# A change to a kernel

A Trainium2 kernel in raw Bass. Each change is traced through the code before it is run; then its result is given, and at the end why.

## The inputs

From the reference program:

~~~python
kernel_name = 'mk_early_fusion_d1_tok_img1024_r4_d7e3c1'
~~~

The reference program's inputs, by name, type and shape:

~~~text
x: float32 [32, 3, 96, 96]
txt: float32 [32, 77, 256]
L0_tok_W_lin: float32 [256, 768]
L0_tok_b_lin: float32 [256]
L0_tok_class_token: float32 [1, 1, 256]
L0_tok_position_embeddings: float32 [1, 37, 256]
L0_attn_Wq: float32 [256, 256]
L0_attn_Wk: float32 [256, 256]
L0_attn_Wv: float32 [256, 256]
L0_attn_Wo: float32 [256, 256]
L0_ffn_gate_w: float32 [8, 256]
L0_ffn_expert_w: float32 [8, 256, 256]
~~~

## The kernel

This version passes the check below. Parts that the changes do not touch are left out, as marked.

~~~python
from contextlib import ExitStack
import concourse.bass as bass
from concourse import mybir
F32 = mybir.dt.float32
F32R = mybir.dt.float32r
F16 = mybir.dt.float16
BF16 = mybir.dt.bfloat16
U32 = mybir.dt.uint32
ALU = mybir.AluOpType
ACT = mybir.ActivationFunctionType
AX_X = mybir.AxisListType.X
P = 128
D = 256
KD = D // P
B = 32
S = 114
# ... lines 17 to 22 left out
NE = 8
GB = 4
PAIRS = B // 2
NG = B // GB
NREST = B * (S - WIN)
RT = NREST // P
RLAST = NREST - RT * P
CH = NE * D // 512
TXT_WIN = WIN - NPATCH - 1
EPS = 1e-5
def fusion_kernel(nc, xT, wlinT, embT, txt_win, rest, rest_last, wqkvo, gateT, expT, consts,
                  out_win, out_rest, out_rest_last):
    ctx = ExitStack()
    with ctx:
# ... lines 37 to 59 left out
        rst = sb("rst", [P, (RT + 1) * D])
# ... lines 61 to 79 left out
        x2_hi = sb("x2_hi", [P, 3, KD, P], F32R)
# ... lines 81 to 88 left out
        ST1, STW = RT + 1, RT + 3
        NST = RT + 5
# ... lines 91 to 102 left out
        names = """d_const d_wlin0 d_wlin1 d_embc d_x d_txt0 d_txt d_rest0 d_rest d_attwqk d_attw d_gate d_exp0 d_exp1 d_out
            zeroed consts_ready patch_const
            attw_hi attw_lo gate_hi gate_lo exp_hi exp_lo_a exp_lo_b
            emb_done emb_added hT_done win_added
            bn1 mv1 rstd1_ve rstd1_pow rstd1 norm1_ready x1T_done x1_hi_done x1_lo_done
            q_done q_taken k_done k_taken v_done v1_taken vr_ready v2_ready v3_ready
            score_done max_done exp_done inv_done
            pT_done pT_hi_done pT_lo_done pv_done attn_ready cT_done cT_hi_done cT_lo_done
            wo_done res_done bnw mvw rstdw_ve rstdw_pow rstdw
            rest_pad bnr mvr rstdr_ve rstdr_pow rstdr
            norm2_ready x2T_done x2_hi_done x2_lo_done
            logit_done top_val logit_taken index_done ex_done gi_done gd_done g0_done g1_done gm_done gs_done
            weights_ready chunk_done chunk_part chunk_used"""
        m = {n: sem(n) for n in names.split()}
        def wait(eng, name, value):
            if not (isinstance(value, int) and value <= 0):
                eng.wait_ge(m[name], value)
        def wait_apart(eng, name, value):
            if not isinstance(value, int):
                eng.wait_ge(m["consts_ready"], 1)
            wait(eng, name, value)
        def win_at(t):
            return win[:, bass.ds(t * D, D)]
        def rst_at(r):
            return rst[:, bass.ds(r * D, D)]
        def tile_no(s, slot):
# ... lines 129 to 149 stand in the diff
            sp.dma_start(xg[:], xT[0]).then_inc(m["d_x"], 16)
            for c in range(KD):
                sp.dma_start(wlin[:, :, P * c:P * (c + 1)],
                             wlinT[:, :, P * c:P * (c + 1)]).then_inc(m[f"d_wlin{c}"], 16)
            sp.wait_ge(m["zeroed"], 1)
            for cols, name in ((slice(0, 2 * D), "d_txt0"), (slice(2 * D, PAIRS * D), "d_txt")):
                for b in range(2):
                    sp.dma_start(win[WIN * b + NPATCH + 1:WIN * (b + 1), cols],
                                 txt_win[b, :, cols]).then_inc(m[name], 16)
                if name == "d_txt0":
# ... lines 160 to 166 stand in the diff
                sp.dma_start(xg[:], xT[s + 2] if isinstance(s, int) else
                             xT[bass.ds(s + 2, 1)].squeeze(0)).then_inc(m["d_x"], 16)
            def store_rest(x, r):
                wait(sp, "chunk_used", CH * (x + 1))
                sp.dma_start(out_rest[:, bass.ds(r * D, D)], rst_at(r)).then_inc(m["d_out"], 16)
            def store_win(x, t):
                wait(sp, "chunk_used", CH * (x + 1))
                sp.dma_start(out_win[:, bass.ds(t * D, D)], win_at(t)).then_inc(m["d_out"], 16)
            wait(sp, "emb_done", 1)
            sp.dma_start(xg[:], xT[1]).then_inc(m["d_x"], 16)
            def superstep(s):
                if not (is_at(s, NG - 2) or is_at(s, NG - 1) or is_at(s, NG)):
                    load_patches(s)
                store_rest(tile_no(s, 0), rest_of(s))
                for n in (1, 2):
                    if first(s):
                        store_rest(tile_no(s, n), 1 + n)
                    else:
                        store_win(tile_no(s, n), 2 * s - 3 + n)
            store_rest(0, 0)
            superstep(0)
            with sp.Fori(1, NG - 2) as s:
                superstep(s)
            for s in (NG - 2, NG - 1, NG):
                superstep(s)
            wait(sp, "chunk_used", CH * (tile_no(NG + 1, 0) + 1))
            sp.dma_start(out_rest_last, rst[0:RLAST, RT * D:(RT + 1) * D]).then_inc(m["d_out"], 16)
            sp.wait_ge(m["d_out"], 16 * (PAIRS + RT + 1))
        @block.gpsimd
        def _(pool):
# ... lines 197 to 199 left out
            pool.memset(eps_col[:, 1:2], -0.5)
            pool.memset(eps_col[:, 3:4], -1.0)
            pool.memset(eps_col[:, 2:3], 1.0).then_inc(m["consts_ready"], 1)
            pool.wait_ge(m["consts_ready"], 1)
            def inverse_deviation(kind, n, c):
                wait(pool, {"rstd1": "mv1", "rstdw": "mvw"}[kind], n + 1)
                pool.tensor_tensor(ve[:, c:c + 1], mv[:, c, 1:2], eps_col[:, 0:1],
                                   ALU.add).then_inc(m[kind + "_ve"], 1)
                wait(pool, kind + "_ve", n + 1)
                pool.tensor_tensor(rstd[:, c:c + 1], ve[:, c:c + 1], eps_col[:, 1:2],
                                   ALU.pow).then_inc(m[kind + "_pow"], 1)
# ... lines 211 to 217 stand in the diff
                pool.wait_ge(m["mvr"], r1)
                pool.tensor_tensor(ve[:, r], mv[:, r, 1], column(0), ALU.add).then_inc(m["rstdr_ve"], 1)
                pool.tensor_tensor(negm[:, r], mv[:, r, 0], column(3), ALU.mult).then_inc(m["rstdr_ve"], 1)
                pool.wait_ge(m["rstdr_ve"], 2 * (n + 1))
                pool.tensor_tensor(rstd[:, r], ve[:, r], column(1), ALU.pow).then_inc(m["rstdr_pow"], 1)
                pool.wait_ge(m["rstdr_pow"], n + 1)
                pool.tensor_tensor(shift[:, r], negm[:, r], rstd[:, r], ALU.mult).then_inc(m["rstdr"], 1)
            def gate(x, slot):
                e, den, w0, w1 = (wexp[:, slot, n:n + 1] for n in range(4))
                wait(pool, "ex_done", x + 1)
                pool.tensor_tensor(den, e, eps_col[:, 2:3], ALU.add).then_inc(m["gd_done"], 1)
# ... lines 229 to 238 left out
                                       ALU.is_equal, ALU.mult).then_inc(m["gm_done"], 1)
                wait(pool, "gm_done", 2 * (x + 1))
                pool.tensor_tensor(wfull[:, slot], wsel[:, slot, 0], wsel[:, slot, 1],
                                   ALU.add).then_inc(m["weights_ready"], 1)
            def last_v_part(g, before, count):
                wait(pool, before, count)
                wait(pool, "v2_ready", 2 * (g + 1))
                wait(pool, "vr_ready", 2 * (g + 1))
                for b in range(2):
                    h = slice(WIN * b, WIN * (b + 1))
                    pool.tensor_tensor(v_bd[2][h, :, b], v_rest[h], v_bd[1][h, :, b],
# ... lines 250 to 256 stand in the diff
            for n in range(2, 4):
                c = slice(n * 512, (n + 1) * 512)
                pool.tensor_tensor(e_lo[:, 1, c], e_raw[:, 1, c], e_hi[:, 1, c].bitcast(F32),
# ... lines 260 to 289 stand in the diff
                return act.activation(out, in_, ACT.Copy, **kw)
            def normalise(out, src, n):
                return act.activation(out, src, ACT.Identity, scale=rstd[:, bass.ds(n, 1)],
                                      bias=shift[:, bass.ds(n, 1)])
            def norm1(g, j):
                wait(act, "rstd1", 2 * g + j + 1)
                normalise(norm_1[:, j], win_at(2 * g + j), ST1 + j).then_inc(m["norm1_ready"], 1)
            def norm2_win(slot, t):
# ... lines 298 to 304 stand in the diff
                copy(x2_hi[:, slot, :], T_[:, :]).then_inc(m["x2_hi_done"], 1)
            def gate_exp(x, slot):
                wait(act, "top_val", x + 1)
                act.activation(wexp[:, slot, 0:1], top8[:, slot, 0:1], ACT.Exp, scale=-1.0,
                               bias=top8[:, slot, 1:2]).then_inc(m["ex_done"], 1)
            def softmax_exp(t, b):
                if b == 0:
                    wait(act, "max_done", t + 1)
                for c in range(8):
                    i = act.activation(prob[:, c, b], SP_[:, b, WIN * c:WIN * (c + 1)], ACT.Exp,
# ... lines 315 to 317 left out
            def prob_hi(t):
                wait(act, "pT_done", t + 1)
                copy(pT_hi[:].rearrange("p c q -> p (c q)"),
                     SP_[:].rearrange("p b n -> p (b n)")).then_inc(m["pT_hi_done"], 1)
            def context_hi(t):
                wait(act, "cT_done", t + 1)
                copy(cT_hi[:].rearrange("p h b q -> p b h q"),
                     U_[:, 0:D].rearrange("p (b h q) -> p b h q", b=2, h=2)).then_inc(m["cT_hi_done"], 1)
            def norm1_hi(g, j):
                wait(act, "x1T_done", 2 * g + j + 1)
                copy(x1_hi[:, :, P * j:P * (j + 1)], T_[:]).then_inc(m["x1_hi_done"], 1)
            def take_q(g):
                wait(act, "q_done", g + 1)
                if first(g):
                    act.wait_ge(m["patch_const"], 1)
                src = PR[:].rearrange("p (n q) -> p n q", q=WIN)
                for hs in range(2):
                    h = slice(WIN * hs, WIN * (hs + 1))
                    copy(q_bd[h].rearrange("p c b h q -> p (c b) h q")[:, :, hs], src[h],
                         scale=DH ** -0.5).then_inc(m["q_taken"], 1)
            def take_k(g):
                wait(act, "k_done", g + 1)
                src = PR[:].rearrange("p (n q) -> p n q", q=WIN)
                for hh in range(4):
                    copy(k_bd[:].rearrange("p c b h k -> p (c b) h k")[:, :, hh], src,
                         scale=head_mask[:, hh:hh + 1]).then_inc(m["k_taken"], 1)
            def take_v(g):
                wait(act, "v_done", g + 1)
                src = PR[:].rearrange("p (n d) -> p n d", d=32)
                for b in range(2):
                    h = slice(WIN * b, WIN * (b + 1))
                    copy(v_bd[0][h, :, b], src[h]).then_inc(m["v1_taken"], 1)
            def second_v_part(g):
                wait(act, "vr_ready", 2 * (g + 1))
                for b in range(2):
                    h = slice(WIN * b, WIN * (b + 1))
                    copy(v_bd[1][h, :, b], v_rest[h]).then_inc(m["v2_ready"], 1)
            norm2_rest(2, 0)
            norm2_rest(0, 1)
# ... lines 357 to 360 left out
            norm2_hi(0, 2)
# ... lines 362 to 366 left out
            norm1(0, 0)
            norm1(0, 1)
            norm1_hi(0, 0)
            norm1_hi(0, 1)
            act.wait_ge(m["d_exp0"], 16)
            copy(e_hi[:, 0], e_raw[:, 0]).then_inc(m["exp_hi"], 1)
            norm2_hi(1, 0)
            act.wait_ge(m["d_exp1"], 16)
            copy(e_hi[:, 1], e_raw[:, 1]).then_inc(m["exp_hi"], 1)
            take_q(0)
            gate_exp(0, 2)
            take_k(0)
            gate_exp(1, 0)
            norm2_rest(1, 2)
            take_v(0)
# ... lines 382 to 428 stand in the diff
                bn_sem, mv_sem = {"1": ("bn1", "mv1"), "w": ("bnw", "mvw"), "r": ("bnr", "mvr")}[kind]
# ... lines 430 to 435 stand in the diff
                                  x2_hi[:, slot, :].bitcast(F32), ALU.subtract).then_inc(m["x2_lo_done"], 1)
            def top_two(x, slot):
                wait(dve, "logit_done", x + 1)
                lg = logit[:, slot]
                dve.reduce_sum(lg, U_[:, 0:2 * NE].rearrange("p (e n) -> p e n", n=2),
                               AX_X).then_inc(m["logit_taken"], 1)
                wait_apart(dve, "logit_taken", x + 1)
                dve.max(top8[:, slot], lg).then_inc(m["top_val"], 1)
                wait_apart(dve, "top_val", x + 1)
                dve.max_index(topi[:, slot], top8[:, slot], lg).then_inc(m["index_done"], 1)
            def experts(x, slot, c, acc):
                if c == 0:
                    wait(dve, "weights_ready", x + 1)
                else:
                    wait(dve, "chunk_used", CH * x + c)
                wait(dve, "chunk_done", CH * x + c + 1)
                for n in range(2):
                    e = 2 * c + n
                    i = dve.scalar_tensor_tensor(out=acc, in0=XB[c % 2][:, D * n:D * (n + 1)],
                                                 scalar=wfull[:, slot, e:e + 1], in1=acc,
                                                 op0=ALU.mult, op1=ALU.add)
                    if n == 0:
                        i.then_inc(m["chunk_part"], 1)
                        wait(dve, "chunk_part", CH * x + c + 1)
                i.then_inc(m["chunk_used"], 1)
            def take_embedding(g):
                wait(dve, "emb_done", g + 1)
                src = PR[:, 0:KD * GB * NPATCH].rearrange("p (c b n) -> p c b n", c=KD, b=GB)
                dve.tensor_tensor(hT[:, :, :, 0:NPATCH], src,
                                  patch_add[:].unsqueeze(2).to_broadcast([P, KD, GB, NPATCH]),
                                  ALU.add).then_inc(m["emb_added"], 1)
            def add_window(g, j):
                t = 2 * g + j
                wait(dve, "hT_done", t + 1)
                dve.tensor_tensor(win_at(t), U_[:, 0:D], win_at(t), ALU.add).then_inc(m["win_added"], 1)
            def window_stats(g, j):
                t = 2 * g + j
                wait_apart(dve, "win_added", t + 1)
                stats("1", t, ST1 + j, win_at(t))
            def norm1_lo(g, j):
                wait(dve, "x1_hi_done", 2 * g + j + 1)
                c = slice(P * j, P * (j + 1))
                dve.tensor_tensor(x1_lo[:, :, c], T_[:], x1_hi[:, :, c].bitcast(F32),
                                  ALU.subtract).then_inc(m["x1_lo_done"], 1)
            def softmax_max(t):
                wait(dve, "score_done", t + 1)
                s = SP_[:].rearrange("p b (c k) -> p (b c) k", k=WIN)
                dve.tensor_reduce(neg_max[:].rearrange("p b c -> p (b c)"), s, AX_X, ALU.max,
                                  negate=True).then_inc(m["max_done"], 1)
            def softmax_inverse(t):
                wait(dve, "exp_done", t + 1)
                dve.reciprocal(sinv[:], ssum[:]).then_inc(m["inv_done"], 1)
            def prob_lo(t):
                wait(dve, "pT_hi_done", t + 1)
                dve.tensor_tensor(pT_lo[:].rearrange("p c q -> p (c q)"), SP_[:].rearrange("p b n -> p (b n)"),
                                  pT_hi[:].rearrange("p c q -> p (c q)"), ALU.subtract).then_inc(m["pT_lo_done"], 1)
            def take_context(t):
# ... lines 493 to 499 left out
            def context_lo(t):
                wait(dve, "cT_hi_done", t + 1)
                dve.tensor_tensor(cT_lo[:].rearrange("p h b q -> p b h q"),
                                  U_[:, 0:D].rearrange("p (b h q) -> p b h q", b=2, h=2),
                                  cT_hi[:].rearrange("p h b q -> p b h q").bitcast(F32),
                                  ALU.subtract).then_inc(m["cT_lo_done"], 1)
            def add_attention(s, j):
                t = 2 * s + j
                wait(dve, "wo_done", t + 1)
                dve.tensor_tensor(win_at(t), U_[:, 0:D], win_at(t), ALU.add).then_inc(m["res_done"], 1)
                wait_apart(dve, "res_done", t + 1)
                stats("w", t, STW + j, win_at(t))
            def v_minus_first(g):
                wait(dve, "v1_taken", 2 * (g + 1))
                src = PR[:].rearrange("p (n d) -> p n d", d=32)
                for b in range(2):
                    h = slice(WIN * b, WIN * (b + 1))
                    dve.tensor_tensor(v_rest[h], src[h], v_bd[0][h, :, b], ALU.subtract).then_inc(m["vr_ready"], 1)
            pad = slice(RLAST, P)
            dve.memset(rst[pad, RT * D:(RT + 1) * D], 0.0).then_inc(m["rest_pad"], 1)
            dve.memset(q_bd[:], 0.0)
            for n in range(3):
                dve.memset(v_bd[n][:], 0.0)
            dve.wait_ge(m["d_embc"], 16)
            for c in range(KD):
                dve.tensor_scalar(patch_add[:, c], emb_add[:, c, 1:NPATCH + 1],
                                  emb_add[:, c, NPATCH + 1:NPATCH + 2], None, ALU.add)
            dve.wait_ge(m["zeroed"], 2)
            dve.tensor_tensor(hT[:, :, :, NPATCH:NPATCH + 1],
                              emb_add[:, :, 0:1].unsqueeze(2).to_broadcast([P, KD, GB, 1]),
# ... lines 530 to 537 stand in the diff
            for j in range(2):
                add_window(0, j)
                window_stats(0, j)
            norm2_lo(0, 2)
            def split_weights(n):
                w = slice(2 * n, 2 * n + 2)
                dve.wait_ge(m["attw_hi"], n + 1)
                dve.tensor_tensor(w_lo[:, w].rearrange("p a b c -> p (a b c)"),
                                  w_raw[:, w].rearrange("p a b c -> p (a b c)"),
                                  w_hi[:, w].rearrange("p a b c -> p (a b c)").bitcast(F32),
# ... lines 548 to 552 left out
            for j in range(2):
                norm1_lo(0, j)
            split_weights(1)
            dve.wait_ge(m["exp_hi"], 1)
            dve.tensor_tensor(e_lo[:, 0], e_raw[:, 0], e_hi[:, 0].bitcast(F32),
                              ALU.subtract).then_inc(m["exp_lo_a"], 1)
            norm2_lo(1, 0)
            top_two(0, 2)
            dve.wait_ge(m["exp_hi"], 2)
            c = slice(0, 1024)
            dve.tensor_tensor(e_lo[:, 1, c], e_raw[:, 1, c], e_hi[:, 1, c].bitcast(F32),
# ... lines 564 to 651 stand in the diff
                n = 0
                for (lh, ll), (rh, rl) in terms:
                    for lhs, rhs in ((lh, rh), (lh, rl), (ll, rh)):
                        n += 1
                        i = pe.matmul(out, lhs, rhs, start=(n == 1), stop=(n == 3 * len(terms)))
                return i
            def transpose_norm2(x, slot):
                wait(pe, "norm2_ready", x + 1)
                for k in range(KD):
                    i = pe.transpose(T_[:, k], norm_2[:, slot, P * k:P * (k + 1)],
                                     ident[:])
                i.then_inc(m["x2T_done"], 1)
            def x2(slot, k):
                return x2_hi[:, slot, k], x2_lo[:, slot, k]
            def logits(x, slot):
                wait(pe, "x2_lo_done", x + 1)
                terms = [(part, k) for k in range(KD) for part in x2(slot, k)]
                for n, (part, k) in enumerate(terms):
                    i = pe.matmul(U_[:, 0:2 * NE], part, g_split[:, k].rearrange("p e n -> p (e n)"),
                                  start=(n == 0), stop=(n == len(terms) - 1))
                i.then_inc(m["logit_done"], 1)
            def experts(x, slot, c):
                wait(pe, "chunk_used", CH * x + c - 1)
                w = slice(512 * c, 512 * (c + 1))
                split_product(XB[c % 2][:], [(x2(slot, k), (e_hi[:, k, w], e_lo[:, k, w]))
                                                  for k in range(KD)]).then_inc(m["chunk_done"], 1)
            def embed(g):
                wait(pe, "d_x", 16 * (g + 1))
                for c in range(KD):
                    if is_at(g, 0):
# ... lines 682 to 686 left out
            def embed_back(g, j):
                wait(pe, "emb_added", g + 1)
                for c in range(KD):
                    i = pe.transpose(U_[:, P * c:P * (c + 1)],
                                     hT[:, c, 2 * j:2 * j + 2].rearrange("p b n -> p (b n)"), ident)
                i.then_inc(m["hT_done"], 1)
            def transpose_norm1(g, j):
                wait(pe, "norm1_ready", 2 * g + j + 1)
                for k in range(KD):
                    i = pe.transpose(T_[:, k], norm_1[:, j, P * k:P * (k + 1)], ident)
                i.then_inc(m["x1T_done"], 1)
            def w_pair(n, k, cols):
                return w_hi[:, n, k, cols], w_lo[:, n, k, cols]
            def project(g, n, name):
                for c in range(KD):
                    i = split_product(PR[:, 2 * P * c:2 * P * (c + 1)],
                                      [(w_pair(n, k, slice(P * c, P * (c + 1))), (x1_hi[:, k], x1_lo[:, k]))
                                       for k in range(KD)])
                i.then_inc(m[name], 1)
            def project_v(g):
# ... lines 707 to 712 left out
            def scores(s, j):
                t = 2 * s + j
                wait(pe, "q_taken", 2 * (s + 1))
                wait(pe, "k_taken", 4 * (s + 1))
# ... lines 717 to 723 left out
            def transpose_prob(t):
                wait(pe, "exp_done", t + 1)
                pt = SP_[:].rearrange("p b (c q) -> p (b c) q", q=P)
                for c in range(8):
                    i = pe.transpose(pt[:, c], prob[:, c].rearrange("p b k -> p (b k)"), ident)
                i.then_inc(m["pT_done"], 1)
            def values(s, j):
# ... lines 731 to 741 left out
            def transpose_context(t):
                wait(pe, "attn_ready", 2 * (t + 1))
                for b in range(2):
                    i = pe.transpose(U_[:, P * b:P * (b + 1)], attn[:, b].rearrange("p c d -> p (c d)"), ident)
                i.then_inc(m["cT_done"], 1)
            def project_out(t):
                wait(pe, "cT_lo_done", t + 1)
                split_product(U_[:, 0:D],
                              [((cT_hi[:, h].rearrange("p b q -> p (b q)"), cT_lo[:, h].rearrange("p b q -> p (b q)")),
                                w_pair(3, h, slice(0, D))) for h in range(2)]).then_inc(m["wo_done"], 1)
            embed(0)
            pe.wait_ge(m["d_const"], 16)
            transpose_norm2(0, 2)
            for j in range(2):
                wait(pe, "win_added", j)
                embed_back(0, j)
            wait(pe, "x2_lo_done", 1)
            transpose_norm1(0, 0)
            wait(pe, "x1_lo_done", 1)
            transpose_norm1(0, 1)
            wait(pe, "x1_lo_done", 2)
            transpose_norm2(1, 0)
            pe.wait_ge(m["attw_lo"], 1)
            project(0, 0, "q_done")
            pe.wait_ge(m["gate_lo"], 1)
            wait(pe, "win_added", 2)
            logits(0, 2)
            wait(pe, "logit_taken", 1)
            logits(1, 0)
            wait(pe, "q_taken", 2)
            project(0, 1, "k_done")
            pe.wait_ge(m["exp_lo_a"], 2)
            pe.wait_ge(m["exp_lo_b"], 2)
            experts(0, 2, 0)
            experts(0, 2, 1)
            wait(pe, "k_taken", 4)
            pe.wait_ge(m["attw_lo"], 2)
            project_v(0)
            experts(0, 2, 2)
            experts(0, 2, 3)
            def superstep(s):
# ... lines 783 to 795 stand in the diff
                else:
# ... lines 797 to 871 stand in the diff
    import concourse.bacc as bacc
    from concourse.bass_utils import run_bass_kernel_spmd
    def chunks(a):
        a = np.asarray(a)
        return np.ascontiguousarray(a.reshape(-1, P, a.shape[-1]).transpose(1, 0, 2))
    x, txt = np.asarray(x), np.asarray(txt)
    xT = x.reshape(NG, GB, 3, 6, 16, 6, 16).transpose(0, 2, 4, 6, 1, 3, 5).reshape(NG, KF, P, GB * NPATCH)
    pos = np.asarray(L0_tok_position_embeddings)[0]
    text_in = txt[:, :TXT_WIN].reshape(PAIRS, 2, TXT_WIN, D).transpose(1, 2, 0, 3).reshape(2, TXT_WIN, PAIRS * D)
    rest = txt[:, TXT_WIN:].reshape(NREST, D)
# ... lines 882 to 886 left out
    ins = {
# ... lines 888 to 892 left out
        "rest": np.ascontiguousarray(rest[:RT * P].reshape(RT, P, D).transpose(1, 0, 2).reshape(P, RT * D)),
        "rest_last": np.ascontiguousarray(rest[RT * P:]),
# ... lines 895 to 899 left out
    outs = {"out_win": (P, PAIRS * D), "out_rest": (P, RT * D), "out_rest_last": (RLAST, D)}
# ... lines 901 to 906 left out
    r = np.concatenate([got["out_rest"].reshape(P, RT, D).transpose(1, 0, 2).reshape(RT * P, D),
                        got["out_rest_last"]]).reshape(B, S - WIN, D)
    return np.concatenate([w[:, NPATCH:NPATCH + 1], w[:, :NPATCH], w[:, NPATCH + 1:], r], axis=1)
~~~

## The check

Each version is built for the chip and then run in the instruction-level simulator with its race detector on. The run must end, and the outputs must be finite and agree with the reference within bounds. A version can fail by a data race, a semaphore race, a deadlock, NaN or inf, wrong values, a read of memory that it has not written, or a refusal by the build. The simulator fills memory that was never written with NaN and refuses most reads of bytes that still belong to an earlier tile.

## Change 1, to the kernel above

~~~diff
--- before.py
+++ after.py
@@ -129,21 +129,20 @@
             return 3 * s + 1 + slot
         def rest_of(s):
             return 1 if is_at(s, 0) else s + 3
-        REST_A, REST_B = 2, 4
+        BATCH = (0, 2, 5, RT - 1, RT + 1)
         def is_at(s, n):
             return isinstance(s, int) and s == n
         def first(s):
             return is_at(s, 0)
-        def attends(s):
-            return not is_at(s, NG)
-        def prepares(s):
-            return not (is_at(s, NG) or is_at(s, NG - 1))
         def supersteps(eng, body):
             body(0)
             with eng.Fori(1, NG - 1) as s:
                 body(s)
-            body(NG - 1)
-            body(NG)
+        S7, S8 = NG - 1, NG
+        T0, T1 = 2 * S7, 2 * S7 + 1
+        X = [tile_no(S7, n) for n in range(3)]
+        Y = [tile_no(S8, n) for n in range(3)]
+        Z = tile_no(S8 + 1, 0)
         block = ctx.enter_context(nc.Block())
         @block.sync
         def _(sp):
@@ -160,7 +159,7 @@
                     sp.dma_start(w_raw[:, 2:4], wqkvo[:, 2:4]).then_inc(m["d_attw"], 16)
                     for k in range(KD):
                         sp.dma_start(e_raw[:, k], expT[:, k]).then_inc(m[f"d_exp{k}"], 16)
-                    sp.dma_start(rst[:, REST_A * D:RT * D], rest[:, REST_A * D:RT * D]).then_inc(m["d_rest"], 16)
+                    sp.dma_start(rst[:, BATCH[1] * D:RT * D], rest[:, BATCH[1] * D:RT * D]).then_inc(m["d_rest"], 16)
             sp.dma_start(rst[0:RLAST, RT * D:(RT + 1) * D], rest_last).then_inc(m["d_rest"], 16)
             def load_patches(s):
                 wait(sp, "emb_done", s + 2)
@@ -211,7 +210,8 @@
                 wait_apart(pool, kind + "_pow", n + 1)
                 pool.tensor_scalar(shift[:, c:c + 1], mv[:, c, 0:1], -1.0,
                                    rstd[:, c:c + 1], ALU.mult, ALU.mult).then_inc(m[kind], 1)
-            def inverse_deviation_rest(n, r0, r1):
+            def inverse_deviation_rest(n):
+                r0, r1 = BATCH[n], BATCH[n + 1]
                 r = slice(r0, r1)
                 def column(c):
                     return eps_col[:, c:c + 1].to_broadcast([P, r1 - r0])
@@ -250,7 +250,7 @@
                                        ALU.subtract).then_inc(m["v3_ready"], 1)
                     wait(pool, "v3_ready", 2 * g + b + 1)
             pool.wait_ge(m["d_const"], 16)
-            inverse_deviation_rest(0, 0, REST_A)
+            inverse_deviation_rest(0)
             inverse_deviation("rstd1", 0, ST1)
             inverse_deviation("rstd1", 1, ST1 + 1)
             pool.wait_ge(m["exp_hi"], 2)
@@ -260,30 +260,35 @@
                                    ALU.subtract).then_inc(m["exp_lo_b"], 1)
             gate(0, 2)
             gate(1, 0)
-            inverse_deviation_rest(1, REST_A, REST_B)
+            inverse_deviation_rest(1)
             pool.wait_ge(m["patch_const"], 1)
             last_v_part(0, "rstdr", 2)
             def superstep(s):
                 gate(tile_no(s, 1), 1)
-                if prepares(s):
-                    inverse_deviation("rstd1", 2 * (s + 1), ST1)
-                    inverse_deviation("rstd1", 2 * (s + 1) + 1, ST1 + 1)
-                if attends(s):
-                    inverse_deviation("rstdw", 2 * s, STW)
-                if first(s):
-                    inverse_deviation_rest(2, REST_B, RT + 1)
+                inverse_deviation("rstd1", 2 * (s + 1), ST1)
+                inverse_deviation("rstd1", 2 * (s + 1) + 1, ST1 + 1)
+                inverse_deviation("rstdw", 2 * s, STW)
                 gate(tile_no(s, 2), 2)
                 gate(tile_no(s + 1, 0), 0)
-                if attends(s):
-                    inverse_deviation("rstdw", 2 * s + 1, STW + 1)
-                if prepares(s):
-                    last_v_part(s + 1, "rstdw", 2 * s + 2)
+                inverse_deviation("rstdw", 2 * s + 1, STW + 1)
+                last_v_part(s + 1, "rstdw", 2 * s + 2)
+                if first(s):
+                    inverse_deviation_rest(2)
+                    inverse_deviation_rest(3)
             supersteps(pool, superstep)
+            gate(X[1], 1)
+            inverse_deviation("rstdw", T0, STW)
+            gate(X[2], 2)
+            gate(Y[0], 0)
+            inverse_deviation("rstdw", T1, STW + 1)
+            gate(Y[1], 1)
+            gate(Y[2], 2)
+            gate(Z, 0)
         @block.scalar
         def _(act):
             act.dma_start(const[:], consts).then_inc(m["d_const"], 16)
             act.dma_start(emb_add[:], embT).then_inc(m["d_embc"], 16)
-            act.dma_start(rst[:, 0:REST_A * D], rest[:, 0:REST_A * D]).then_inc(m["d_rest0"], 16)
+            act.dma_start(rst[:, 0:BATCH[1] * D], rest[:, 0:BATCH[1] * D]).then_inc(m["d_rest0"], 16)
             act.dma_start(w_raw[:, 0:2], wqkvo[:, 0:2]).then_inc(m["d_attwqk"], 16)
             act.dma_start(g_raw[:], gateT).then_inc(m["d_gate"], 16)
             def copy(out, in_, **kw):
@@ -298,7 +303,7 @@
                 wait(act, "rstdw", t + 1)
                 normalise(norm_2[:, slot], win_at(t), STW + slot - 1).then_inc(m["norm2_ready"], 1)
             def norm2_rest(slot, r):
-                wait(act, "rstdr", (1 if r < REST_A else 2 if r < REST_B else 3) if isinstance(r, int) else 3)
+                wait(act, "rstdr", sum(r >= n for n in BATCH[:-1]) if isinstance(r, int) else len(BATCH) - 1)
                 normalise(norm_2[:, slot], rst_at(r), r).then_inc(m["norm2_ready"], 1)
             def norm2_hi(x, slot):
                 wait(act, "x2T_done", x + 1)
@@ -382,47 +387,59 @@
             second_v_part(0)
             def superstep(s):
                 norm2_hi(tile_no(s, 1), 1)
-                if attends(s):
-                    softmax_exp(2 * s, 0)
-                    softmax_exp(2 * s, 1)
+                softmax_exp(2 * s, 0)
+                softmax_exp(2 * s, 1)
                 gate_exp(tile_no(s, 1), 1)
-                if attends(s):
-                    prob_hi(2 * s)
-                if prepares(s):
-                    norm1(s + 1, 0)
+                prob_hi(2 * s)
+                norm1(s + 1, 0)
                 if first(s):
                     norm2_rest(2, 3)
                 else:
                     norm2_win(2, 2 * s - 1)
-                if prepares(s):
-                    norm1(s + 1, 1)
-                    norm1_hi(s + 1, 0)
-                    norm1_hi(s + 1, 1)
-                if attends(s):
-                    softmax_exp(2 * s + 1, 0)
-                    context_hi(2 * s)
+                norm1(s + 1, 1)
+                norm1_hi(s + 1, 0)
+                norm1_hi(s + 1, 1)
+                softmax_exp(2 * s + 1, 0)
+                context_hi(2 * s)
                 norm2_hi(tile_no(s, 2), 2)
-                if attends(s):
-                    softmax_exp(2 * s + 1, 1)
-                if prepares(s):
-                    take_q(s + 1)
+                softmax_exp(2 * s + 1, 1)
+                take_q(s + 1)
                 norm2_rest(0, rest_of(s + 1))
-                if attends(s):
-                    prob_hi(2 * s + 1)
+                prob_hi(2 * s + 1)
                 gate_exp(tile_no(s, 2), 2)
-                if prepares(s):
-                    take_k(s + 1)
+                take_k(s + 1)
                 norm2_hi(tile_no(s + 1, 0), 0)
-                if attends(s):
-                    norm2_win(1, 2 * s)
-                if prepares(s):
-                    take_v(s + 1)
+                norm2_win(1, 2 * s)
+                take_v(s + 1)
                 gate_exp(tile_no(s + 1, 0), 0)
-                if attends(s):
-                    context_hi(2 * s + 1)
-                if prepares(s):
-                    second_v_part(s + 1)
+                context_hi(2 * s + 1)
+                second_v_part(s + 1)
             supersteps(act, superstep)
+            norm2_hi(X[1], 1)
+            softmax_exp(T0, 0)
+            softmax_exp(T0, 1)
+            gate_exp(X[1], 1)
+            prob_hi(T0)
+            norm2_win(2, T0 - 1)
+            softmax_exp(T1, 0)
+            context_hi(T0)
+            norm2_hi(X[2], 2)
+            softmax_exp(T1, 1)
+            norm2_rest(0, rest_of(S8))
+            prob_hi(T1)
+            gate_exp(X[2], 2)
+            norm2_hi(Y[0], 0)
+            norm2_win(1, T0)
+            gate_exp(Y[0], 0)
+            context_hi(T1)
+            norm2_hi(Y[1], 1)
+            norm2_win(2, T1)
+            gate_exp(Y[1], 1)
+            norm2_hi(Y[2], 2)
+            norm2_rest(0, RT)
+            gate_exp(Y[2], 2)
+            norm2_hi(Z, 0)
+            gate_exp(Z, 0)
         @block.vector
         def _(dve):
             def stats(kind, n, slot, src):
@@ -430,6 +447,9 @@
                 dve.bn_stats(bn[:, slot], src).then_inc(m[bn_sem], 1)
                 wait_apart(dve, bn_sem, n + 1)
                 dve.bn_aggr(mv[:, slot], bn[:, slot]).then_inc(m[mv_sem], 1)
+            def rest_stats(n):
+                for r in range(BATCH[n], BATCH[n + 1]):
+                    stats("r", r, r, rst_at(r))
             def norm2_lo(x, slot):
                 wait(dve, "x2_hi_done", x + 1)
                 dve.tensor_tensor(x2_lo[:, slot, :], T_[:, :],
@@ -530,8 +550,7 @@
                               emb_add[:, :, NPATCH + 2:].unsqueeze(2).to_broadcast([P, KD, GB, 1]),
                               ALU.add).then_inc(m["patch_const"], 1)
             dve.wait_ge(m["d_rest0"], 16)
-            for r in range(REST_A):
-                stats("r", r, r, rst_at(r))
+            rest_stats(0)
             dve.wait_ge(m["patch_const"], 1)
             take_embedding(0)
             dve.wait_ge(m["d_txt0"], 32)
@@ -564,88 +583,109 @@
                               ALU.subtract).then_inc(m["exp_lo_a"], 1)
             top_two(1, 0)
             dve.wait_ge(m["d_rest"], 32)
-            for r in range(REST_A, REST_B):
-                stats("r", r, r, rst_at(r))
+            dve.wait_ge(m["rest_pad"], 1)
+            rest_stats(1)
             experts(0, 2, 0, rst_at(0))
             experts(0, 2, 1, rst_at(0))
+            rest_stats(2)
             v_minus_first(0)
             experts(0, 2, 2, rst_at(0))
             experts(0, 2, 3, rst_at(0))
             dve.wait_ge(m["d_txt"], 32)
-            dve.wait_ge(m["rest_pad"], 1)
             def superstep(s):
                 x = [tile_no(s, n) for n in range(3)]
                 acc = [rst_at(rest_of(s))] + [rst_at(2 + n) if first(s) else win_at(2 * s - 2 + n)
                                               for n in range(2)]
-                if attends(s):
-                    softmax_max(2 * s)
+                softmax_max(2 * s)
                 norm2_lo(x[1], 1)
-                if prepares(s):
-                    take_embedding(s + 1)
+                take_embedding(s + 1)
                 experts(x[0], 0, 0, acc[0])
                 top_two(x[1], 1)
-                if prepares(s):
-                    add_window(s + 1, 0)
+                add_window(s + 1, 0)
                 experts(x[0], 0, 1, acc[0])
-                if prepares(s):
-                    window_stats(s + 1, 0)
+                window_stats(s + 1, 0)
                 experts(x[0], 0, 2, acc[0])
-                if prepares(s):
-                    add_window(s + 1, 1)
-                if attends(s):
-                    prob_lo(2 * s)
-                if prepares(s):
-                    window_stats(s + 1, 1)
-                if attends(s):
-                    softmax_inverse(2 * s)
+                add_window(s + 1, 1)
+                prob_lo(2 * s)
+                window_stats(s + 1, 1)
+                softmax_inverse(2 * s)
                 experts(x[0], 0, 3, acc[0])
                 experts(x[1], 1, 0, acc[1])
-                if attends(s):
-                    take_context(2 * s)
-                if prepares(s):
-                    norm1_lo(s + 1, 0)
-                if attends(s):
-                    softmax_max(2 * s + 1)
-                if prepares(s):
-                    norm1_lo(s + 1, 1)
+                take_context(2 * s)
+                norm1_lo(s + 1, 0)
+                softmax_max(2 * s + 1)
+                norm1_lo(s + 1, 1)
                 experts(x[1], 1, 1, acc[1])
-                if attends(s):
-                    context_lo(2 * s)
+                context_lo(2 * s)
                 norm2_lo(x[2], 2)
                 experts(x[1], 1, 2, acc[1])
-                if attends(s):
-                    add_attention(s, 0)
+                add_attention(s, 0)
                 experts(x[1], 1, 3, acc[1])
+                top_two(x[2], 2)
+                prob_lo(2 * s + 1)
+                softmax_inverse(2 * s + 1)
                 if first(s):
-                    for r in range(REST_B, RT + 1):
-                        stats("r", r, r, rst_at(r))
-                top_two(x[2], 2)
-                if attends(s):
-                    prob_lo(2 * s + 1)
-                    softmax_inverse(2 * s + 1)
+                    rest_stats(3)
                 experts(x[2], 2, 0, acc[2])
-                if prepares(s):
-                    norm2_lo(tile_no(s + 1, 0), 0)
-                    take_context(2 * s + 1)
-                    top_two(tile_no(s + 1, 0), 0)
-                    v_minus_first(s + 1)
-                    context_lo(2 * s + 1)
-                    experts(x[2], 2, 1, acc[2])
-                else:
-                    norm2_lo(tile_no(s + 1, 0), 0)
-                    experts(x[2], 2, 1, acc[2])
-                    if attends(s):
-                        take_context(2 * s + 1)
-                    top_two(tile_no(s + 1, 0), 0)
-                    if attends(s):
-                        context_lo(2 * s + 1)
+                norm2_lo(tile_no(s + 1, 0), 0)
+                take_context(2 * s + 1)
+                top_two(tile_no(s + 1, 0), 0)
+                v_minus_first(s + 1)
+                context_lo(2 * s + 1)
+                experts(x[2], 2, 1, acc[2])
                 experts(x[2], 2, 2, acc[2])
-                if attends(s):
-                    add_attention(s, 1)
+                add_attention(s, 1)
                 experts(x[2], 2, 3, acc[2])
             supersteps(dve, superstep)
+            acc = [rst_at(rest_of(S7)), win_at(T0 - 2), win_at(T0 - 1)]
+            softmax_max(T0)
+            norm2_lo(X[1], 1)
+            experts(X[0], 0, 0, acc[0])
+            top_two(X[1], 1)
+            for c in (1, 2, 3):
+                experts(X[0], 0, c, acc[0])
+            prob_lo(T0)
+            softmax_inverse(T0)
+            experts(X[1], 1, 0, acc[1])
+            experts(X[1], 1, 1, acc[1])
+            softmax_max(T1)
+            take_context(T0)
+            experts(X[1], 1, 2, acc[1])
+            context_lo(T0)
+            norm2_lo(X[2], 2)
+            experts(X[1], 1, 3, acc[1])
+            add_attention(S7, 0)
+            top_two(X[2], 2)
+            prob_lo(T1)
+            softmax_inverse(T1)
+            norm2_lo(Y[0], 0)
+            experts(X[2], 2, 0, acc[2])
+            take_context(T1)
+            top_two(Y[0], 0)
+            experts(X[2], 2, 1, acc[2])
+            experts(X[2], 2, 2, acc[2])
+            context_lo(T1)
+            experts(X[2], 2, 3, acc[2])
+            add_attention(S7, 1)
+            acc = [rst_at(rest_of(S8)), win_at(T0), win_at(T1)]
+            norm2_lo(Y[1], 1)
+            experts(Y[0], 0, 0, acc[0])
+            top_two(Y[1], 1)
+            experts(Y[0], 0, 1, acc[0])
+            norm2_lo(Y[2], 2)
+            experts(Y[0], 0, 2, acc[0])
+            top_two(Y[2], 2)
+            experts(Y[0], 0, 3, acc[0])
+            experts(Y[1], 1, 0, acc[1])
+            norm2_lo(Z, 0)
+            experts(Y[1], 1, 1, acc[1])
+            top_two(Z, 0)
+            experts(Y[1], 1, 2, acc[1])
+            experts(Y[1], 1, 3, acc[1])
             for c in range(CH):
-                experts(tile_no(NG + 1, 0), 0, c, rst_at(RT))
+                experts(Y[2], 2, c, acc[2])
+            for c in range(CH):
+                experts(Z, 0, c, rst_at(RT))
         @block.tensor
         def _(pe):
             def split_product(out, terms, count=None):
@@ -783,13 +823,11 @@
                 x = [tile_no(s, n) for n in range(3)]
                 nx = tile_no(s + 1, 0)
                 g = s + 1
-                if attends(s):
-                    scores(s, 0)
+                scores(s, 0)
                 wait(pe, "x2_lo_done", x[1])
                 transpose_norm2(x[1], 1)
-                if prepares(s):
-                    wait(pe, "vr_ready", 2 * g)
-                    embed(g)
+                wait(pe, "vr_ready", 2 * g)
+                embed(g)
                 experts(x[0], 0, 0)
                 if first(s):
                     wait(pe, "logit_taken", x[1])
@@ -797,75 +835,108 @@
                     wait(pe, "res_done", 2 * s)
                 logits(x[1], 1)
                 experts(x[0], 0, 1)
-                if prepares(s):
-                    wait(pe, "logit_taken", x[1] + 1)
-                    embed_back(g, 0)
+                wait(pe, "logit_taken", x[1] + 1)
+                embed_back(g, 0)
                 experts(x[0], 0, 2)
-                if prepares(s):
-                    wait(pe, "win_added", 2 * g + 1)
-                    embed_back(g, 1)
-                if attends(s):
-                    transpose_prob(2 * s)
+                wait(pe, "win_added", 2 * g + 1)
+                embed_back(g, 1)
+                transpose_prob(2 * s)
                 experts(x[0], 0, 3)
                 experts(x[1], 1, 0)
-                if attends(s):
-                    values(s, 0)
-                if prepares(s):
-                    wait(pe, "x2_lo_done", x[1] + 1)
-                    transpose_norm1(g, 0)
-                if attends(s):
-                    scores(s, 1)
-                if prepares(s):
-                    wait(pe, "x1_lo_done", 2 * g + 1)
-                    transpose_norm1(g, 1)
+                values(s, 0)
+                wait(pe, "x2_lo_done", x[1] + 1)
+                transpose_norm1(g, 0)
+                scores(s, 1)
+                wait(pe, "x1_lo_done", 2 * g + 1)
+                transpose_norm1(g, 1)
                 experts(x[1], 1, 1)
-                if attends(s):
-                    if prepares(s):
-                        wait(pe, "win_added", 2 * g + 2)
-                    else:
-                        wait(pe, "logit_taken", x[1] + 1)
-                    transpose_context(2 * s)
-                if prepares(s):
-                    wait(pe, "x1_lo_done", 2 * g + 2)
-                    project(g, 0, "q_done")
-                else:
-                    wait(pe, "x2_lo_done", x[2])
+                wait(pe, "win_added", 2 * g + 2)
+                transpose_context(2 * s)
+                wait(pe, "x1_lo_done", 2 * g + 2)
+                project(g, 0, "q_done")
                 transpose_norm2(x[2], 2)
                 experts(x[1], 1, 2)
-                if attends(s):
-                    project_out(2 * s)
+                project_out(2 * s)
                 experts(x[1], 1, 3)
-                if attends(s):
-                    wait(pe, "res_done", 2 * s + 1)
-                else:
-                    wait(pe, "logit_taken", x[1] + 1)
+                wait(pe, "res_done", 2 * s + 1)
                 logits(x[2], 2)
-                if attends(s):
-                    transpose_prob(2 * s + 1)
-                if prepares(s):
-                    wait(pe, "q_taken", 2 * (g + 1))
-                    project(g, 1, "k_done")
+                transpose_prob(2 * s + 1)
+                wait(pe, "q_taken", 2 * (g + 1))
+                project(g, 1, "k_done")
                 experts(x[2], 2, 0)
-                if attends(s):
-                    values(s, 1)
+                values(s, 1)
                 wait(pe, "x2_lo_done", nx)
                 transpose_norm2(nx, 0)
-                if prepares(s):
-                    wait(pe, "k_taken", 4 * (g + 1))
-                    project_v(g)
+                wait(pe, "k_taken", 4 * (g + 1))
+                project_v(g)
                 wait(pe, "logit_taken", nx)
                 logits(nx, 0)
                 experts(x[2], 2, 1)
-                if attends(s):
-                    wait(pe, "logit_taken", nx + 1)
-                    transpose_context(2 * s + 1)
+                wait(pe, "logit_taken", nx + 1)
+                transpose_context(2 * s + 1)
                 experts(x[2], 2, 2)
-                if attends(s):
-                    project_out(2 * s + 1)
+                project_out(2 * s + 1)
                 experts(x[2], 2, 3)
             supersteps(pe, superstep)
+            scores(S7, 0)
+            wait(pe, "x2_lo_done", X[1])
+            transpose_norm2(X[1], 1)
+            experts(X[0], 0, 0)
+            wait(pe, "res_done", T0)
+            logits(X[1], 1)
+            for c in (1, 2, 3):
+                experts(X[0], 0, c)
+            transpose_prob(T0)
+            experts(X[1], 1, 0)
+            experts(X[1], 1, 1)
+            scores(S7, 1)
+            values(S7, 0)
+            experts(X[1], 1, 2)
+            wait(pe, "logit_taken", X[2])
+            transpose_context(T0)
+            wait(pe, "x2_lo_done", X[2])
+            transpose_norm2(X[2], 2)
+            experts(X[1], 1, 3)
+            project_out(T0)
+            experts(X[2], 2, 0)
+            wait(pe, "res_done", T1)
+            logits(X[2], 2)
+            transpose_prob(T1)
+            experts(X[2], 2, 1)
+            wait(pe, "x2_lo_done", Y[0])
+            transpose_norm2(Y[0], 0)
+            values(S7, 1)
+            wait(pe, "logit_taken", Y[0])
+            logits(Y[0], 0)
+            experts(X[2], 2, 2)
+            wait(pe, "logit_taken", Y[1])
+            transpose_context(T1)
+            experts(X[2], 2, 3)
+            project_out(T1)
+            wait(pe, "x2_lo_done", Y[1])
+            transpose_norm2(Y[1], 1)
+            experts(Y[0], 0, 0)
+            wait(pe, "res_done", T1 + 1)
+            logits(Y[1], 1)
+            experts(Y[0], 0, 1)
+            wait(pe, "x2_lo_done", Y[2])
+            transpose_norm2(Y[2], 2)
+            experts(Y[0], 0, 2)
+            wait(pe, "logit_taken", Y[2])
+            logits(Y[2], 2)
+            experts(Y[0], 0, 3)
+            experts(Y[1], 1, 0)
+            wait(pe, "x2_lo_done", Z)
+            transpose_norm2(Z, 0)
+            experts(Y[1], 1, 1)
+            wait(pe, "logit_taken", Z)
+            logits(Z, 0)
+            experts(Y[1], 1, 2)
+            experts(Y[1], 1, 3)
             for c in range(CH):
-                experts(tile_no(NG + 1, 0), 0, c)
+                experts(Y[2], 2, c)
+            for c in range(CH):
+                experts(Z, 0, c)
 def kernel(x, txt, L0_tok_W_lin, L0_tok_b_lin, L0_tok_class_token, L0_tok_position_embeddings,
            L0_attn_Wq, L0_attn_Wk, L0_attn_Wv, L0_attn_Wo, L0_ffn_gate_w, L0_ffn_expert_w):
     import numpy as np
~~~

### Trace

1. Hunks in order.
 - Constants: `BATCH = (0, 2, 5, RT - 1, RT + 1)` replaces `REST_A`, `REST_B`; `attends`, `prepares` go; `supersteps` now runs s=0 and s=1..6; names `S7 S8 T0 T1 X Y Z` are added.
 - sync and act DMAs: slice bound `BATCH[1]`, still 2.
 - pool: `inverse_deviation_rest(n)` takes bounds from `BATCH`; batches 2 and 3 move to the end of superstep 0; straight tail.
 - act: `norm2_rest` threshold on `rstdr`; straight tail.
 - dve: `rest_stats(n)`; `rest_pad` wait moves earlier; batch 2 goes before the loop, batch 3 into superstep 0; straight tail.
 - pe: conditions removed; straight tail, in which `scores(S7, 1)` precedes `values(S7, 0)`.

2. Numbers. `CH` = 8*256/512 = 4, `NG` = 8, `PAIRS` = 16. With `WIN` = 64 (two windows fill 128 partitions), `NREST` = 32*50 = 1600, `RT` = 12, `RLAST` = 64. Batches are [0,2), [2,5), [5,11), [11,13). T0=14, T1=15, X=[22,23,24], Y=[25,26,27], Z=28: 29 tiles, which is 16 windows plus 13 rest tiles.

3. Loop body. The old conditions were all true for s=0..6, so dropping them leaves trips 1..6 the same, apart from the `rstdr` threshold. Only trip 0 and the two last supersteps change.

4. Does any read of `rstd`/`shift` precede its batch? `norm2_rest(0,1)` waits 1; tiles 2, 3 and 4 wait 2 and lie in [2,5). A register r waits `len(BATCH) - 1` = 4. Tail tile 11 gives 4, and so does tile 12. The pool posts `rstdr` 3 and 4 at the end of its trip 0, while act first wants 4 in trip 1 for tile 5. Pool's `last_v_part(1, ...)` before it needs only act and dve work of trip 0. No cycle.

5. Statistics. `mvr` is awaited at 2, 5, 11, 13, and dve posts r=0..12 in order. Tiles 2..12 are read after `d_rest` 32, tile 12's pad after `rest_pad` 1. Pool waits `rstdr_ve` at 2(n+1) and `rstdr_pow` at n+1 for n=0..3, which match its increments. Columns written late (5..12) are disjoint from column 4, which act reads in trip 0. Closed by `wait_ge(m["mvr"], r1)`.

6. Tail counts. Per-tile order is X1, X2, Y0, Y1, Y2, Z in `norm2_hi`, `norm2_lo`, `logits`, `top_two`, `gate_exp` and `gate`. The `norm2_ready` order is win 13 (X2), rest 11 (Y0), win 14 (Y1), win 15 (Y2), rest 12 (Z); X1's win 12 came from trip 6. Expert chunks run X0..Z in the same order on pe and dve. The accumulators rst 10, win 12, 13, rst 11, win 14, 15, rst 12 match the sync engine's unchanged stores.

7. Bank `T_`. Before transposing X1, X2, Y0, Y1, Y2, Z, pe waits `x2_lo_done` 23, 24, 25, 26, 27, 28, each meaning the previous tile was read. `norm2_lo` itself waits `x2_hi_done`, so act's read is covered.

8. Bank `U_`. Logits X1 waits `res_done` 14. Context T0 waits `logit_taken` 24 (X1 taken). `project_out(T0)` waits `cT_lo_done` 15. Logits X2 waits `res_done` 15; logits Y0 waits `logit_taken` 25; context T1 waits 26; logits Y1 waits `res_done` 16; Y2 waits 27; Z waits 28. Each wait covers the last reader.

9. Slot reuse. pe transposes Y0 after X0's last chunk, Y1 after X1's, Y2 after X2's, Z after Y0's; the Trainium skill says matmuls start and complete in program order, so x2 slots are free by then. For `wfull`, `top_two(Y0)` follows X0 c3 on dve, `top_two(Y1)` follows X1 c3, `top_two(Y2)` follows X2 c3, `top_two(Z)` follows Y0 c3; pool's gate starts from `ex_done` after that.

10. Deadlock, first half. pe's X1.1 needs `chunk_used` 92 (X0.3), and dve reaches X0.3 before `prob_lo(T0)`. Then scores T1, values T0, X1.2 (93 = X1.0). dve does X1.0, X1.1, `softmax_max(T1)`, `take_context(T0)`, X1.2: the same order. Context T0, transpose X2 and X1.3 (94) serve `context_lo`, `norm2_lo(X2)` and X1.3. `project_out(T0)` serves `add_attention`; logits X2 waits for that, then `top_two(X2)`.

11. Second half. Transpose T1 serves `prob_lo(T1)`. Transpose Y0 comes after X2.1, which needs 96 (X1.3), already done. X2.2 needs 97 (X2.0); dve does that after `norm2_lo(Y0)`, with weights from `gate(X2)`, which follows `inverse_deviation("rstdw", T0)`, already fed. `take_context(T1)`, `top_two(Y0)`, X2.1, X2.2, `context_lo(T1)`, X2.3 and `add_attention` find their pe work issued. `norm2_win(2, T1)` needs `rstdw` 16: pool passes `gate(Y0)`, fed by `gate_exp(Y0, 0)` earlier on act. Y0.2 needs 101 (Y0.0), Y1.0 needs 103 (Y0.2); transpose Z needs `x2_lo_done` 28 from `norm2_lo(Y2)`, which dve does before Y0.2. No cycle appears.

12. Softmax state. `softmax_max(T1)` overwrites `neg_max` after `softmax_inverse(T0)` waited `exp_done`, so act has read it. `ssum` is rewritten only after `max_done` 16, behind the reciprocal on dve's FIFO. `sinv` for T1 comes after `take_context(T0)`. `pT_hi` for T1 waits `pT_done`, which pe posts after values T0. `attn` for T1 is written after `context_lo(T0)` waited `cT_hi_done`, hence after the transpose read it.

13. The swap: may `scores(S7, 1)` write `SP_` while `prob_hi`/`prob_lo` of T0 read it? The only printed waits in `scores` are `q_taken` and `k_taken`; X1.1's `chunk_used` 92 is met before `prob_lo(T0)`. Formerly values T0 came first. A wait on `pT_lo_done` would close this, inside `scores` or not at all; the rest of `scores` and all of `values` and `take_context` are left out.

14. Where does values write? Not `T_`, `U_` or `PR` by the loop's waits: `transpose_norm1`, `logits(nx, 0)` and `project_v` follow it with no wait on `attn_ready`. `T_`, `U_`, `PR`, two `XB` and two for `SP_` make seven banks, so an eighth is possible. No printed line shows a conflict.

15. Weighing. Printed counts, bank hand-overs and the rest batches all close, and no cycle is found. The riskiest new access is `scores(S7, 1)` into `SP_` ahead of values T0; its closing line would lie in the omitted part of `scores`. If that wait is absent, a data race would be first. The printed lines show no fault, so a pass is forecast.

Verdict before the run: it passes the check (chance of passing: 72 in 100).

### Result

The version failed with a data race.

~~~text
RaceCondition: Single-core race (core 0)
READ(x2_hi) without proper synchronization with prior op WRITE(x2_hi) which is Activation instruction #474, but this READ is only synchronized with Activation instructions through #473.
Prior Instruction I-872 : ACT Activation wait:S[x2T_done]>=25 out=[dt.float32r@x2_hi_set+512:[[768, 128], [1, 256]]] in=[dt.float32@norm_t_bank_set:[[256, 128], [1, 256]], 0, 1, 0] func=ActivationFunctionType.Copy  update:S[x2_hi_done]++1
Current Instruction I-2660 :  PE Matmult wait:S[chunk_used]>=95 out=[dt.float32@expert_bank0_set:[[512, 128], [1, 512]]] in=[dt.float32r@e_hi_set:[[4096, 128], [1, 512]], dt.float32r@x2_hi_set+512:[[768, 128], [1, 128]]] start_tensor_calc=True stop_tensor_calc=False tile_size=(128, 128) tile_position=(0, 0) 
~~~

## Trying a fix

The PE matmul I-2660 reads `x2_hi` slot 2 (offset 512) unsynchronised with ACT #474, the copy that wrote it after `x2T_done` 25. X[2] is 24, so the writer is `norm2_hi(X[2], 2)`. PE's `chunk_used` 95 is 4*24+0-1, hence `experts(X[2], 2, 0)`; 95 only says that DVE used X[1] chunk 2. In the loop `logits(x[2], 2)` comes first, and its `x2_lo_done` wait covers the chunks. The new tail puts this chunk before `wait(pe, "res_done", T1)` and `logits(X[2], 2)`. The repair must order the chunk after both halves of slot 2: `x2_lo_done` 25 does, since `norm2_lo` waits `x2_hi_done` 25. A wait keeps the new interleaving, which moving the chunk would undo. Every other tail tile has its logits before its first chunk.

~~~diff
--- before.py
+++ after.py
@@ -899,4 +899,5 @@
             experts(X[1], 1, 3)
             project_out(T0)
+            wait(pe, "x2_lo_done", X[2] + 1)
             experts(X[2], 2, 0)
             wait(pe, "res_done", T1)
~~~

The count 25 is posted by `norm2_lo(X[2], 2)`, which stands on DVE before X[1] chunk 3 and `add_attention(S7, 0)`. Its inputs, the context transpose of T0 and the transpose of X[2], are already issued on PE, so the wait closes no cycle. Bank 0 is still guarded by 95. The remaining risk is a second fault in a later tail part or behind left-out lines; the printed slot, bank and count chains close, so a pass is likely. Chance of passing: 90 in 100.

The patched version passed the check.

The pass confirms that the wait for 25 closes the reported race and that no second fault stood behind it in the simulator; the patched version was not run on a chip. It cures the fault: both halves of slot 2 are complete before the chunk starts. The wait also holds back the chunk's first products, which read only `x2_hi`; its later ones need `x2_lo` in any case. By the printed waits, moving the chunk below `logits(X[2], 2)` would also mend it; that was not run.

## Why change 1 failed

PE's helper `experts` waits only for `chunk_used`, which frees a bank and says nothing of the operands. Before the change, the `x2_lo_done` wait inside `logits(x[2], 2)` stood ahead of `experts(x[2], 2, 0)` and covered them. A chip would be exposed too: the Trainium skill says engines run in parallel and only semaphores order them. Not run on a chip.

The trace in hindsight. Step 9 holds, but it stopped short. It asked whether PE's new transposes overwrite x2 slots still in use, and never whether the first expert chunk of a tile reads a slot already filled. Step 8 placed "Logits X2 waits `res_done` 15" and step 10 listed X1.3 and `project_out(T0)`, but neither compared the position of `logits(X[2], 2)` with that of the tile's first chunk.

Step 10 treated the order purely as a deadlock matter, and step 15's "The printed lines show no fault" was therefore false.

The order that step 13 suspected, `scores(S7, 1)` ahead of `values(S7, 0)`, is unchanged in the patched version, where the checker raised nothing.

To carry over. When a schedule is unrolled and calls are reordered, check for each moved consumer which earlier call carried the wait for its operands, since a helper such as `experts` may rely on the wait inside `logits`.
